# A change to a kernel

A Trainium2 kernel in Tile for eight cores. Each change is traced through the code before it is run; then its result is given, and at the end why.

## The inputs

From the reference program:

~~~python
kernel_name = 'mk_perceiver_d1_seqx_r4_47c91e'
~~~

The reference program's inputs, by name, type and shape, before any split over the cores:

~~~text
x: bfloat16 [64, 32, 512]
ctx_1024: bfloat16 [64, 257, 256]
L0_xattn_Wq: bfloat16 [512, 2048]
L0_xattn_Wk: bfloat16 [256, 2048]
L0_xattn_Wv: bfloat16 [256, 2048]
L0_xattn_Wo: bfloat16 [2048, 512]
L0_xattn_gq: bfloat16 [128]
L0_xattn_gk: bfloat16 [128]
L0_attn_key: bfloat16 [2, 512, 512]
L0_attn_value: bfloat16 [2, 512, 512]
L0_attn_Wqkv: bfloat16 [1536, 512]
L0_attn_Wproj: bfloat16 [512, 512]
L0_attn_bproj: bfloat16 [512]
L0_ffn_gate_w: bfloat16 [8, 512]
L0_ffn_gate_b: bfloat16 [8]
L0_ffn_bias: bfloat16 [8]
L0_ffn_w1: bfloat16 [8, 352, 512]
L0_ffn_b1: bfloat16 [8, 352]
L0_ffn_w2: bfloat16 [8, 512, 352]
L0_ffn_b2: bfloat16 [8, 512]
~~~

## The kernel

This version passes the check below.

~~~python
import concourse.bass as bass
from concourse import mybir
from concourse.masks import make_identity
from concourse.kernels.custom_comms.mesh import (
    tile_mesh_allgather_device,
    tile_mesh_alltoall_device,
)
F32 = mybir.dt.float32
BF = mybir.dt.bfloat16
I32 = mybir.dt.int32
AF = mybir.ActivationFunctionType
OP = mybir.AluOpType
AX = mybir.AxisListType
ET = mybir.EngineType
GROUPS = [list(range(8))]
BIG = 3.0e38
def input_shard_spec():
    return {}
def kernel(tc, ins, outs):
    nc = tc.nc
    P = 128
    NB, SQ, T, C, D, H = 8, 32, 257, 256, 512, 16
    EPS = 1e-5
    x, ctx = ins["x"], ins["ctx_1024"]
    out = outs[0]
    ORDERED = {ET.PE, ET.Activation, ET.DVE, ET.SP, ET.Pool}
    with (
        tc.sbuf_pool(name="const", bufs=1) as cpool,
        tc.sbuf_pool(name="wts", bufs=1) as wpool,
        tc.sbuf_pool(name="act", bufs=1) as apool,
        tc.sbuf_pool(name="work", bufs=2) as work,
        tc.sbuf_pool(name="small", bufs=5) as small,
        tc.psum_pool(name="psk", bufs=3) as psk,
        tc.psum_pool(name="psm", bufs=2) as psm,
        tc.manual_schedule(engines=ORDERED),
    ):
        wk = wpool.tile([P, 2, 2048], BF, name="wk", tag="s8")
        wq = wpool.tile([P, 4, 2048], BF, name="wq", tag="s1")
        qs = wpool.tile([P, H, 256], BF, name="qs", tag="s2b")
        sqq = wpool.tile([P, NB, H, SQ], BF, name="sqq", tag="s2c")
        wpp = wpool.tile([P, 2, 4, 512], BF, name="wpp", tag="s2a")
        wpn = apool.tile([P, 4, 512], BF, name="wpn", tag="oT")
        wp = wpool.tile([P, 2, 4, 4, P], BF, name="wp")
        ctxn = wpool.tile([P, NB, 2, C], BF, name="ctxn", tag="cn")
        ctx3 = wpool.tile([P, NB, C], BF, name="ctx3")
        wv = wpool.tile([P, 2, 2048], BF, name="wv")
        xs = apool.tile([P, 2, D], BF, name="xs")
        sm = cpool.tile([16, 896], BF, name="sm")
        smT = cpool.tile([P, 7, 16], BF, name="smT")
        gcol = cpool.tile([P, 2], BF, name="gcol")
        ident = cpool.tile([P, P], BF, name="ident")
        ones = cpool.tile([P, 32], BF, name="ones")
        bp = wpool.tile([P, D], BF, name="bp")
        b2p = wpool.tile([P, D], BF, name="b2p")
        gb = wpool.tile([P, 2, 8], BF, name="gb")
        gbs = wpool.tile([P, 8], F32, name="gbs")
        gqk = cpool.tile([P, 1], F32, name="gqk")
        def bases(eng):
            pid = eng.partition_id()
            par = pid // 4
            quad = pid % 4
            return [par * 16 + quad * 4, quad * 4 - par * 16 + 17]
        ctxf = ctx[:, :, :].rearrange("b t c -> (b t) c")
        ctxr = ctx[:, :, :].rearrange("(i r) t c -> r i t c", r=32)
        xf_ = x[:, :, :].rearrange("b q d -> (b q) d")
        def pos(b):
            t, p = b // 4, b % 4
            i = p // 2 if t == 0 else 1 - p // 2
            return t, p, i, p % 2
        OFF = [0] * 4 + [15] * 4
        ctxTt = {}
        def load_ctxT(b):
            t, p, i, cl = pos(b)
            ctxTt[b] = wpool.tile([P, 2, 272], BF, name="ctxT", bufs=4)
            r0 = (base[cl] + (32 * i + 2 * t)) * T - OFF[b]
            nc.sync.dma_start_transpose(out=ctxTt[b][:], in_=ctxf[bass.ds(r0, 272), :])
        def cT(b, cc):
            return ctxTt[b][:, cc, OFF[b] : OFF[b] + T]
        def load_xs(b, eng, bs):
            t, p, i, cl = pos(b)
            r0 = (bs[cl] + (32 * i + 2 * t)) * SQ
            eng.dma_start(out=xs[32 * p : 32 * p + 32, t, :], in_=xf_[bass.ds(r0, 32), :])
        def sidx(b):
            t, p, i, cl = pos(b)
            return 4 * t + 2 * i + cl
        def load_ctxn(t):
            for b in range(4 * t, 4 * t + 4):
                t, p, i, cl = pos(b)
                nc.sync.dma_start(
                    out=ctxn[:, b, :, :],
                    in_=ctxr[bass.ds(base[cl] + 2 * t, 1), i, 0:256, :].rearrange("o (k p) c -> p (o k) c", p=P),
                )
            for cl in range(2):
                nc.sync.dma_start(
                    out=ctx3[0:1, 4 * t : 4 * t + 4, :].rearrange("p (i l) c -> p l i c", l=2)[:, cl],
                    in_=ctxr[bass.ds(base[cl] + 2 * t, 1), :, 256, :],
                )
        wkv = ins["L0_xattn_Wk"][:, :].rearrange("(k p) n -> p k n", p=P)
        wqv = ins["L0_xattn_Wq"][:, :].rearrange("(k p) n -> p k n", p=P)
        def load_wk(eng, j):
            eng.dma_start(out=wk[:, :, 512 * j : 512 * j + 512], in_=wkv[:, :, 512 * j : 512 * j + 512])
        load_wk(nc.scalar, 0)
        nc.scalar.preload_act_table_set("natural_log_exp_and_others")
        base = bases(nc.sync)
        load_ctxT(0)
        for j in range(1, 4):
            load_wk(nc.sync, j)
        for b in range(2):
            load_xs(b, nc.sync, base)
        load_ctxT(1)
        make_identity(nc, ident[:])
        pbase = bases(nc.gpsimd)
        for b in (4, 5, 6, 7, 2, 3):
            load_xs(b, nc.gpsimd, pbase)
        nc.vector.memset(sm[:], 0.0)
        nc.vector.memset(ones[:], 1.0)
        eps_t = cpool.tile([P, 1], F32, name="eps")
        nc.vector.memset(eps_t[:], EPS)
        for i, nm_ in enumerate(("L0_xattn_gq", "L0_xattn_gk")):
            nc.scalar.dma_start(out=gcol[:, i : i + 1], in_=ins[nm_][:].unsqueeze(1))
        def LSM():
            nc.sync.dma_start(out=sm[0:8, 0:512], in_=ins["L0_ffn_gate_w"][:, :])
            nc.sync.dma_start(out=sm[0:8, 512:768], in_=ins["L0_ffn_b1"][:, 0:256])
            nc.sync.dma_start(out=sm[0:8, 768:896], in_=ins["L0_ffn_b1"][:, 224:352])
        def LSMT():
            nc.sync.dma_start_transpose(out=smT[:], in_=sm[:])
        for j in range(4):
            nc.sync.dma_start(out=wq[:, :, 512 * j : 512 * j + 512], in_=wqv[:, :, 512 * j : 512 * j + 512])
        load_ctxT(2)
        load_ctxT(3)
        nc.sync.dma_start(
            out=wpn[:], in_=ins["L0_attn_Wproj"][:, :].rearrange("(a p) n -> p a n", p=P)
        )
        NPB = 2
        pbuf = [apool.tile([P, 4, 384], BF, name=f"pbuf{i}") for i in range(NPB)]
        for i in range(NPB):
            nc.vector.memset(pbuf[i][:, :, 256:384], 0.0)
        nc.vector.memset(b2p[:], 0.0)
        nc.vector.memset(ctx3[:], 0.0)
        def MS():
            for t in range(2):
                nc.gpsimd.memset(a2i[t][:], 0.0)
            nc.gpsimd.memset(combp[:], 0.0)
        warm = psm.tile([P, P], F32, name="warm", tag="m")
        for _ in range(30):
            nc.tensor.matmul(warm[:], lhsT=ident[:], rhs=ident[:], start=True, stop=True)
        sqt, rkt, mnt, smt = {}, {}, {}, {}
        st = {}
        def rsqrt(v, eng):
            y = small.tile([P, 1], F32, name="nry")
            if eng == "act":
                nc.scalar.activation(out=y[:], in_=v, func=AF.Ln, bias=eps_t[:], scale=1.0)
                nc.scalar.activation(out=y[:], in_=y[:], func=AF.Exp, scale=-0.5)
                return y
            a = small.tile([P, 1], F32, name="nra")
            n = small.tile([P, 1], F32, name="nrn")
            t = small.tile([P, 1], F32, name="nrt")
            nc.vector.tensor_scalar(out=a[:], in0=v, scalar1=EPS, scalar2=None, op0=OP.add)
            nc.vector.tensor_scalar(
                out=t[:].bitcast(I32), in0=a[:].bitcast(I32), scalar1=1, scalar2=None,
                op0=OP.logical_shift_right,
            )
            nc.vector.tensor_scalar(out=n[:], in0=a[:], scalar1=-0.5, scalar2=None, op0=OP.mult)
            nc.vector.tensor_scalar(
                out=y[:].bitcast(I32), in0=t[:].bitcast(I32), scalar1=-1.0, scalar2=float(0x5F3759DF),
                op0=OP.mult, op1=OP.add,
            )
            for _ in range(2):
                nc.vector.scalar_tensor_tensor(
                    out=t[:], in0=y[:], scalar=n[:], in1=y[:], op0=OP.mult, op1=OP.mult
                )
                nc.vector.scalar_tensor_tensor(
                    out=y[:], in0=t[:], scalar=1.5, in1=y[:], op0=OP.add, op1=OP.mult
                )
            return y
        def transpose_half(dst, src, eng):
            tp = psm.tile([P, 4, P], BF, name="tp", tag="m")
            for k in range(4):
                nc.tensor.transpose(tp[:, k, :], src[:, k * P : (k + 1) * P], ident[:])
            if eng == "act":
                nc.scalar.copy(out=dst, in_=tp[:])
            else:
                nc.vector.tensor_copy(out=dst, in_=tp[:])
        kbt = {}
        def K(b, hp):
            if hp == 0:
                kbt[b] = apool.tile([P, H, T], BF, name=f"kb{b}", tag=f"kb{b % 3}")
            if hp % 2 == 0:
                sqt[b, hp // 2] = work.tile([P, 4, T], BF, name="sq", bufs=4)
            sq = sqt[b, hp // 2]
            kp = psk.tile([P, 2, 512], F32, name="kp", tag="k")
            for i in range(2):
                h = 2 * hp + i
                for cc in range(2):
                    nc.tensor.matmul(
                        kp[:, i, 0:T], lhsT=wk[:, cc, h * P : (h + 1) * P], rhs=cT(b, cc),
                        start=(cc == 0), stop=(cc == 1),
                    )
            kd = kbt[b][:, 2 * hp : 2 * hp + 2, :]
            if hp in ((0, 4) if b < 7 else (0, 3, 4)):
                nc.vector.tensor_copy(out=kd, in_=kp[:, :, 0:T])
            else:
                nc.scalar.copy(out=kd, in_=kp[:, :, 0:T])
            dst = sq[:, 2 * (hp % 2) : 2 * (hp % 2) + 2, :]
            eng = nc.gpsimd if hp % 2 == 0 and not (b == NB - 1 and hp == 6) else nc.vector
            eng.tensor_tensor(out=dst, in0=kd, in1=kd, op=OP.mult)
        def S(b, gp):
            ss = psk.tile([P, 2, 512], F32, name="ss", tag="k")
            for i in range(2):
                sq = sqt.pop((b, 2 * gp + i))
                for j in range(4):
                    nc.tensor.matmul(
                        ss[32 * j : 32 * j + 32, i, 0:T], lhsT=ones[:, 0:32], rhs=sq[:, j, :],
                        start=True, stop=True, tile_position=(0, 32 * j),
                    )
            rk = work.tile([P, 2, T], F32, name="rk", bufs=5)
            nc.scalar.activation(out=rk[:], in_=ss[:, :, 0:T], func=AF.Ln, bias=eps_t[:], scale=1.0 / 128.0)
            st["rk", b, gp] = rk
            for i in range(2):
                rkt[b, 2 * gp + i] = rk[:, i, :]
        def S2(b, gp):
            rk = st["rk", b, gp]
            nc.scalar.activation(out=rk[:], in_=rk[:], func=AF.Exp, scale=-0.5)
        def Cc(b, g):
            if b == NB - 1:
                if g % 2 == 0:
                    st["sp7"] = psk.tile([P, 2, 512], F32, name="sp7", tag="k")
                sp = st["sp7"][:, g % 2, :]
            else:
                sp = psm.tile([P, 512], F32, name="sp", tag="m")[:]
            for j in range(4):
                h = 4 * g + j
                nc.tensor.matmul(
                    sp[32 * j : 32 * j + 32, 0:T], lhsT=qs[:, h, b * SQ : (b + 1) * SQ], rhs=kbt[b][:, h, :],
                    start=True, stop=True, tile_position=(0, 32 * j),
                )
            if g == 0:
                mnt[b] = small.tile([P, 4], F32, name="mn", bufs=4)
                smt[b] = small.tile([P, 4], F32, name="sme", bufs=4)
            st["sp", b, g] = sp
            if b < NB - 1:
                Cr(b, g)
        def Cr(b, g):
            sp = st["sp", b, g]
            rk = rkt[b, g]
            nc.vector.tensor_tensor_reduce(
                out=rk, in0=sp[:, 0:T], in1=rk, scale=rq[:, b * 4 + g : b * 4 + g + 1], scalar=-BIG,
                op0=OP.mult, op1=OP.max, accum_out=mnt[b][:, g : g + 1],
            )
            if g % 2 == 1 or b == NB - 1:
                m2 = mnt[b][:, g - 1 : g + 1] if b < NB - 1 else mnt[b][:, g : g + 1]
                nc.vector.tensor_scalar(out=m2, in0=m2, scalar1=-1.0, scalar2=None, op0=OP.mult)
        def E(b, g):
            rk = rkt.pop((b, g))
            pb_ = pbuf[b % NPB]
            nc.scalar.activation(
                out=pb_[:, g, 0:T], in_=rk, func=AF.Exp, bias=mnt[b][:, g : g + 1], scale=1.0,
                accum_out=smt[b][:, g : g + 1],
            )
        def F(b, g2):
            pb_ = pbuf[b % NPB]
            s2 = smt[b][:, 2 * g2 : 2 * g2 + 2]
            nc.vector.reciprocal(out=s2, in_=s2)
            for g in (2 * g2, 2 * g2 + 1):
                nc.vector.tensor_scalar(
                    out=pb_[:, g, 0:258], in0=pb_[:, g, 0:258], scalar1=smt[b][:, g : g + 1], scalar2=None,
                    op0=OP.mult,
                )
        pTt, avTt = {}, {}
        def Tr(b, parts=(0, 1, 2, 3)):
            if b not in pTt:
                pTt[b] = work.tile([P, 12, P], BF, name="pT")
            lo, hi = parts[0], parts[-1] + 1
            nc.sync.dma_start_transpose(
                out=pTt[b][:, 3 * lo : 3 * hi, :], in_=pbuf[b % NPB][:, lo:hi, :].rearrange("p g t -> p (g t)")
            )
        def TrP(g2):
            if g2 == 0:
                pTt[7] = work.tile([P, 12, P], BF, name="pT")
                st["tpP"] = psk.tile([P, 16, P], BF, name="tpP", tag="k")
            tpP = st["tpP"]
            for i in range(6):
                g, c = 2 * g2 + i // 3, i % 3
                nc.tensor.transpose(
                    tpP[:, 8 * g2 + i, :], pbuf[7 % NPB][:, g, c * P : (c + 1) * P], ident[:]
                )
        def TrPe(g2):
            tpP = st["tpP"]
            cp = nc.vector.tensor_copy if g2 == 0 else nc.scalar.copy
            cp(out=pTt[7][:, 6 * g2 : 6 * g2 + 6, :], in_=tpP[:, 8 * g2 : 8 * g2 + 6, :])
        def V(b, cc):
            if b % 4 == 0 and cc == 0:
                avTt[b // 4] = apool.tile([P, 2, H, P], BF, name="avT")
            avT = avTt[b // 4]
            pTv = pTt[b][:].rearrange("p (g c) n -> p g c n", c=3)
            if b == NB - 1:
                if cc == 0:
                    st["avp"] = psk.tile([P, 2, 512], F32, name="avp7", tag="k")
                ap_ = st["avp"][:, cc, :]
            else:
                ap_ = psm.tile([P, 512], F32, name="avp", tag="m")[:]
            for ch in range(3):
                lw = ctxn[:, b, ch, cc * P : (cc + 1) * P] if ch < 2 else ctx3[:, sidx(b), cc * P : (cc + 1) * P]
                nc.tensor.matmul(
                    ap_.rearrange("p (g n) -> p g n", g=4), lhsT=lw, rhs=pTv[:, :, ch, :],
                    start=(ch == 0), stop=(ch == 2),
                )
            st["avq", b, cc] = ap_
            if b < 5:
                Ve(b, cc)
        def Ve(b, cc):
            avT, ap_ = avTt[b // 4], st["avq", b, cc]
            cp = nc.scalar.copy if b == NB - 1 and cc == 0 else nc.vector.tensor_copy
            cp(
                out=avT[:, cc, :, (b % 4) * SQ : (b % 4 + 1) * SQ],
                in_=ap_.rearrange("p (h q) -> p h q", h=H),
            )
        xT = work.tile([P, 4, 256], BF, name="xT", tag="t2", bufs=3)
        rq = apool.tile([P, 32], F32, name="rq")
        def LN1(t):
            st_ = small.tile([P, 6], F32, name="lnst")
            nc.vector.bn_stats(out=st_[:], in_=xs[:, t, :])
            mv = small.tile([P, 2], F32, name="lnmv")
            nc.vector.bn_aggr(out=mv[:], in_=st_[:])
            st["mv1", t] = mv
        def LN1b(t):
            mv = st["mv1", t]
            rs = rsqrt(mv[:, 1:2], "act")
            xn = work.tile([P, D], BF, name="xn", tag="t1", bufs=5)
            nc.vector.tensor_scalar(
                out=xn[:], in0=xs[:, t, :], scalar1=mv[:, 0:1], scalar2=rs[:], op0=OP.subtract, op1=OP.mult
            )
            st["ln1", t] = xn
        def LT1(t):
            transpose_half(xT[:, :, t * P : (t + 1) * P], st["ln1", t], "dve")
        def GQK():
            nc.vector.tensor_scalar(
                out=gqk[:], in0=gcol[:, 0:1], scalar1=float(128.0**-0.5), scalar2=None, op0=OP.mult
            )
            nc.vector.tensor_tensor(out=gqk[:], in0=gqk[:], in1=gcol[:, 1:2], op=OP.mult)
        def Q(hp):
            qp_ = psm.tile([P, 2, 256], F32, name="qps", tag="m")
            for i in range(2):
                h = 2 * hp + i
                for k in range(4):
                    nc.tensor.matmul(
                        qp_[:, i, :], lhsT=wq[:, k, h * P : (h + 1) * P], rhs=xT[:, k, :],
                        start=(k == 0), stop=(k == 3),
                    )
            nc.scalar.copy(out=qs[:, 2 * hp : 2 * hp + 2, :], in_=qp_[:])
            src = qs[:, 2 * hp : 2 * hp + 2, :].rearrange("p h (b q) -> p h b q", b=NB)
            nc.vector.tensor_tensor(
                out=sqq[:, :, 2 * hp : 2 * hp + 2, :].rearrange("p b h q -> p h b q"),
                in0=src, in1=src, op=OP.mult,
            )
            nc.vector.tensor_scalar(
                out=qs[:, 2 * hp : 2 * hp + 2, :], in0=qs[:, 2 * hp : 2 * hp + 2, :], scalar1=gqk[:],
                scalar2=None, op0=OP.mult,
            )
        def RQ():
            rqp = psm.tile([P, 32], F32, name="rqp", tag="m")
            for b in range(NB):
                for g in range(4):
                    nc.tensor.matmul(
                        rqp[:, b * 4 + g : b * 4 + g + 1], lhsT=sqq[:, b, 4 * g : 4 * g + 4, :],
                        rhs=ones[:, 0:1], start=True, stop=True,
                    )
            nc.scalar.activation(out=rq[:], in_=rqp[:], func=AF.Ln, bias=eps_t[:], scale=1.0 / 128.0)
            nc.scalar.activation(out=rq[:], in_=rq[:], func=AF.Exp, scale=-0.5)
        x1 = apool.tile([P, 2, D], F32, name="x1")
        x2 = apool.tile([P, 2, D], F32, name="x2")
        a2i = [apool.tile([P, 8, P], BF, name=f"a2i{t}") for t in range(2)]
        wts = {}
        def WV(hf, h4):
            if h4 == 0:
                st["oT", hf] = apool.tile([P, H, P], BF, name="oT")
            oT, avT = st["oT", hf], avTt[hf]
            op_ = psm.tile([P, 4, P], F32, name="op", tag="m")
            for i in range(4):
                h = 4 * h4 + i
                for cc in range(2):
                    nc.tensor.matmul(
                        op_[:, i, :], lhsT=wv[:, cc, h * P : (h + 1) * P], rhs=avT[:, cc, h, :],
                        start=(cc == 0), stop=(cc == 1),
                    )
            if hf == 0:
                nc.vector.tensor_copy(out=oT[:, 4 * h4 : 4 * h4 + 4, :], in_=op_[:])
            else:
                nc.scalar.copy(out=oT[:, 4 * h4 : 4 * h4 + 4, :], in_=op_[:])
        def WO(hf, h4):
            if h4 == 0:
                st["xo", hf] = psk.tile([P, 2, 512], F32, name="xo", tag="k")[:, 0, :]
            xo, wo = st["xo", hf], wts["wo"]
            for h in range(4 * h4, 4 * h4 + 4):
                nc.tensor.matmul(xo, lhsT=st["oT", hf][:, h, :], rhs=wo[:, h, :], start=(h == 0), stop=(h == 15))
        def X1(hf):
            nc.vector.tensor_tensor(out=x1[:, hf, :], in0=st["xo", hf], in1=xs[:, hf, :], op=OP.add)
        def X1s(hf):
            st_ = small.tile([P, 6], F32, name="lnst")
            nc.vector.bn_stats(out=st_[:], in_=x1[:, hf, :])
            mv = small.tile([P, 2], F32, name="lnmv")
            nc.vector.bn_aggr(out=mv[:], in_=st_[:])
            st["mv2", hf] = mv
        def X1b(hf):
            mv = st["mv2", hf]
            rs = rsqrt(mv[:, 1:2], "act")
            xn = work.tile([P, D], BF, name="xn", tag="t1", bufs=5)
            nc.vector.tensor_scalar(
                out=xn[:], in0=x1[:, hf, :], scalar1=mv[:, 0:1], scalar2=rs[:], op0=OP.subtract, op1=OP.mult
            )
            st["xn", hf] = xn
        def TR2(hf):
            xT2 = work.tile([P, 4, P], BF, name="xT2", tag="t1", bufs=5)
            transpose_half(xT2[:], st["xn", hf], "act")
            st["xT2", hf] = xT2
        def QK(hf, w):
            if w == 0:
                st["qkT", hf] = work.tile([P, 2, 4, P], BF, name="qkT", tag="t2", bufs=3)
            qkT, xT2 = st["qkT", hf], st["xT2", hf]
            if hf == 0:
                if w == 0:
                    st["qkp"] = psk.tile([P, 2, 4, P], F32, name="qkp", tag="k")
                qkp = st["qkp"][:, w]
            else:
                qkp = psm.tile([P, 4, P], F32, name="qkp", tag="m")[:]
            for g in range(4):
                for k in range(4):
                    nc.tensor.matmul(
                        qkp[:, g, :], lhsT=wts["wqkv"][:, g, w, k, :], rhs=xT2[:, k, :],
                        start=(k == 0), stop=(k == 3),
                    )
            st["qkp", hf, w] = qkp
            if hf == 1:
                QKe(hf, w)
        def QKe(hf, w):
            nc.scalar.copy(out=st["qkT", hf][:, w, :, :], in_=st["qkp", hf, w])
        def VV(hf):
            vp = psm.tile([P, 512], F32, name="vp", tag="m")
            for k in range(4):
                nc.tensor.matmul(
                    vp[:].rearrange("p (g n) -> p g n", g=4), lhsT=st["xT2", hf][:, k, :], rhs=wts["wqkv"][:, :, 2, k, :],
                    start=(k == 0), stop=(k == 3),
                )
            vs = work.tile([P, H, SQ], BF, name="vs", tag="t1", bufs=5)
            nc.scalar.copy(out=vs[:], in_=vp[:].rearrange("p (h n) -> p h n", h=H))
            st["vs", hf] = vs
        def SA(hf, i2):
            qkT = st["qkT", hf]
            if i2 == 0:
                st["e", hf] = work.tile([P, 4, 4, 32], F32, name="e", tag="t2", bufs=3)
            e = st["e", hf]
            sa = psk.tile([P, 2, 512], F32, name="sa", tag="k")
            for g in range(4):
                for ii in range(2):
                    i = 2 * i2 + ii
                    for b4 in range(4):
                        nc.tensor.matmul(
                            sa[32 * b4 : 32 * b4 + 32, ii, 32 * g : 32 * g + 32],
                            lhsT=qkT[32 * i : 32 * i + 32, 0, g, 32 * b4 : 32 * b4 + 32],
                            rhs=qkT[32 * i : 32 * i + 32, 1, g, 32 * b4 : 32 * b4 + 32],
                            start=True, stop=True, tile_position=(32 * i, 32 * b4),
                        )
            sav = sa[:, :, 0:128].rearrange("p i (g k) -> p i g k", g=4)
            amx = small.tile([P, 2, 4], F32, name="amx")
            nc.vector.tensor_reduce(out=amx[:], in_=sav, axis=AX.X, op=OP.max)
            nc.vector.tensor_tensor(
                out=e[:, 2 * i2 : 2 * i2 + 2, :, :], in0=sav,
                in1=amx[:].unsqueeze(3).to_broadcast([P, 2, 4, 32]), op=OP.subtract,
            )
        def SM(hf):
            e = st["e", hf]
            pa = work.tile([P, 4, 4, 32], F32, name="pa", tag="t2", bufs=3)
            asm = small.tile([P, 16], F32, name="asm")
            pan = work.tile([P, 16, 32], BF, name="pan", tag="t1", bufs=5)
            paT = work.tile([P, 16, 32], BF, name="paT", tag="t1", bufs=5)
            for i2 in range(2):
                sl = slice(2 * i2, 2 * i2 + 2)
                nc.scalar.activation(out=pa[:, sl], in_=e[:, sl], func=AF.Exp, scale=float(32.0**-0.5))
            if hf == 1:
                nc.scalar.preload_act_table_set("silu_and_others")
            st["pa", hf], st["asm", hf], st["pan", hf], st["paT", hf] = pa, asm, pan, paT
        def SMn(hf):
            pa, asm, pan, paT = st["pa", hf], st["asm", hf], st["pan", hf], st["paT", hf]
            for i2 in range(2):
                sl = slice(8 * i2, 8 * i2 + 8)
                pv = pa[:].rearrange("p i g k -> p (i g) k")[:, sl, :]
                nc.vector.tensor_reduce(out=asm[:, sl], in_=pv, axis=AX.X, op=OP.add)
                nc.vector.reciprocal(out=asm[:, sl], in_=asm[:, sl])
                nc.vector.tensor_tensor(
                    out=pan[:, sl, :], in0=pv, in1=asm[:, sl].unsqueeze(2).to_broadcast([P, 8, 32]), op=OP.mult
                )
                nc.vector.transpose(
                    out=paT[:, sl, :].rearrange("p a q -> p (a q)"),
                    in_=pan[:, sl, :].rearrange("p a q -> p (a q)"),
                )
        def AV(hf):
            ca = psk.tile([P, 2, 512], F32, name="ca", tag="k")
            for h in sorted(range(H), key=lambda h: h % 4):
                for p in range(4):
                    t_, p_, i, cl = pos(4 * hf + p)
                    pt = 2 * cl + i
                    hc = h ^ 2 if hf == 1 else h
                    nc.tensor.matmul(
                        ca[32 * pt : 32 * pt + 32, 0, 32 * hc : 32 * hc + 32],
                        lhsT=st["vs", hf][32 * p : 32 * p + 32, h, :],
                        rhs=st["paT", hf][32 * p : 32 * p + 32, (h % 4) * 4 + h // 4, :],
                        start=True, stop=True, tile_position=(32 * p, 32 * pt),
                    )
            for cl in range(2):
                for k1 in range(2):
                    src = ca[64 * cl : 64 * cl + 64, 0, :].rearrange("p (m k c q) -> p m k c q", m=4, k=2, c=2)[
                        :, :, :, k1, :
                    ]
                    dst = a2i[hf][64 * cl : 64 * cl + 64, :, :].rearrange(
                        "p (s m) (k c q) -> p m s k c q", s=2, k=2, c=2
                    )[:, :, cl ^ k1, :, k1, :]
                    if k1 == 0 or hf == 0:
                        nc.vector.tensor_copy(out=dst, in_=src)
                    else:
                        nc.scalar.copy(out=dst, in_=src)
        w1f = ins["L0_ffn_w1"][:, :, :].rearrange("e h d -> (e h) d")
        w2f = ins["L0_ffn_w2"][:, :, :].rearrange("e d h -> (e d) h")
        wov = ins["L0_xattn_Wo"][:, :].rearrange("(k p) n -> p k n", p=P)
        def LW1(s):
            tg = {2: "kb2", 3: "kb0"}.get(s, f"w1T{s}")
            t = (apool if s > 1 else wpool).tile([P, 4, 704], BF, name=f"w1T{s}", tag=tg)
            wts["w1", s] = t
            nc.sync.dma_start_transpose(out=t[:], in_=w1f[704 * s : 704 * s + 704, :])
        def LW2(c, s):
            if s == 0:
                wts["w2", c] = wpool.tile([P, 4096], BF, name=f"w2T{c}", tag=("s2a", "s2c", "s8")[c])
            c0 = (0, 128, 224)[c]
            t = wts["w2", c]
            nc.sync.dma_start_transpose(
                out=t[:, 2048 * s : 2048 * s + 2048].unsqueeze(1), in_=w2f[2048 * s : 2048 * s + 2048, c0 : c0 + P]
            )
        def LWO(k):
            if k == 0:
                wts["wo"] = wpool.tile([P, H, D], BF, name="wo", tag="s1")
            nc.sync.dma_start(out=wts["wo"][:, 4 * k : 4 * k + 4, :], in_=wov[:, 4 * k : 4 * k + 4, :])
        def LQKV():
            wqn = wpool.tile([P, 12, 512], BF, name="wqn", tag="s1")
            src = ins["L0_attn_Wqkv"][:, :].rearrange("(g hh c n) d -> hh c n g d", g=4, hh=4, c=3)
            dst = wqn[:].rearrange("p (g c) d -> p c g d", g=4)
            for hh in range(4):
                for c in range(3):
                    nc.sync.dma_start(out=dst[32 * hh : 32 * hh + 32, c, :, :], in_=src[hh, c])
            wts["wqn"] = wqn
        def LQKV2():
            wqkv = wpool.tile([P, 4, 3, 4, P], BF, name="wqkv")
            for i in range(2):
                nc.sync.dma_start_transpose(
                    out=wqkv[:, 2 * i : 2 * i + 2].rearrange("p g c k n -> p (g c k) n"),
                    in_=wts["wqn"][:, 6 * i : 6 * i + 6, :].rearrange("p a d -> p (a d)"),
                )
            wts["wqkv"] = wqkv
        def LWP(s_, a):
            if True:
                if True:
                    for cl in range(2):
                        xx = (cl + s_) % 2
                        nc.gpsimd.tensor_copy(
                            out=wpp[:, s_, a, :].rearrange("p (m c i n) -> p c m i n", m=4, c=2, i=2)[:, cl],
                            in_=wpn[:, a, :].rearrange("p (i x m n) -> p x m i n", i=2, x=2, m=4)[:, xx],
                        )
        def LWP2():
            for s_ in range(2):
                nc.sync.dma_start_transpose(
                    out=wp[:, s_].rearrange("p a m n -> p (a m) n"),
                    in_=wpp[:, s_].rearrange("p a n -> p (a n)"),
                )
        def LB():
            nc.sync.dma_start(out=bp[:], in_=ins["L0_attn_bproj"][:].partition_broadcast(P))
            nc.sync.dma_start(out=b2p[0:8, :], in_=ins["L0_ffn_b2"][:, :])
            nc.sync.dma_start(out=gb[:, 0, :], in_=ins["L0_ffn_gate_b"][:].partition_broadcast(P))
            nc.sync.dma_start(out=gb[:, 1, :], in_=ins["L0_ffn_bias"][:].partition_broadcast(P))
        def GB():
            nc.vector.tensor_tensor(out=gbs[:], in0=gb[:, 0, :], in1=gb[:, 1, :], op=OP.add)
        def LWV():
            nc.sync.dma_start(out=wv[:], in_=ins["L0_xattn_Wv"][:, :].rearrange("(k p) n -> p k n", p=P))
        b1f = cpool.tile([P, 3, 8], F32, name="b1f")
        def B1():
            nc.vector.tensor_copy(out=b1f[:], in_=smT[:, 4:7, 0:8])
        def BP(hf):
            nc.gpsimd.tensor_tensor(
                out=x2[64:128, 1 - hf, :], in0=x1[64:128, hf, :], in1=bp[64:128, :], op=OP.add
            )
            nc.gpsimd.tensor_tensor(out=x2[0:64, hf, :], in0=x1[0:64, hf, :], in1=bp[0:64, :], op=OP.add)
        guard = cpool.tile([P, 1], BF, name="guard")
        def A2A(o):
            if o == 0:
                for src in (pTt[6][:, 0, 0:1], wts["w1", 3][:, 0, 0:1], wts["w2", 2][:, 4095:4096]):
                    nc.gpsimd.tensor_copy(out=guard[:], in_=src)
            if o == 0:
                lt = apool.tile([P, 4096], BF, name="late0", tag="kb1")
            else:
                lt = wpool.tile([P, 4096], BF, name="late1", tag="s2b")
            st["a2o", o] = lt[:, 0:1024].rearrange("p (r t) -> p r t", r=8)
            st["cb", o] = lt[:, 1024:2048].rearrange("p (e t) -> p e t", e=8)
            st["fin", o] = lt[:, 2048:2560]
            st["xT3", o] = lt[:, 2560:3072].rearrange("p (k t) -> p k t", k=4)
            st["xL3", o] = lt[:, 3072:3584].rearrange("p (k t) -> p k t", k=4)
            tile_mesh_alltoall_device(tc, st["a2o", o], a2i[o][:], replica_groups=GROUPS)
        combp = apool.tile([P, 2, P], BF, name="combp")
        combT = apool.tile([P, 2, P], BF, name="combT")
        def PJ(o):
            xo = psm.tile([P, 512], F32, name="xp", tag="m")
            for r in range(8):
                nc.tensor.matmul(
                    xo[:].rearrange("p (a n) -> p a n", a=4), lhsT=st["a2o", o][:, r, :],
                    rhs=wp[:, r // 4, :, r % 4, :], start=(r == 0), stop=(r == 7),
                )
            st["xp", o] = xo
        def X2(o):
            nc.vector.tensor_tensor(out=x2[:, o, :], in0=st["xp", o][:], in1=x2[:, o, :], op=OP.add)
        def LN3(o):
            src = x2[:, o, :]
            st_ = small.tile([P, 6], F32, name="lnst")
            nc.vector.bn_stats(out=st_[:], in_=src)
            mv = small.tile([P, 2], F32, name="lnmv")
            nc.vector.bn_aggr(out=mv[:], in_=st_[:])
            rs = rsqrt(mv[:, 1:2], "act" if o == 0 else "dve")
            nm = small.tile([P, 1], F32, name="lnnm")
            nc.vector.tensor_scalar(
                out=nm[:], in0=mv[:, 0:1], scalar1=rs[:], scalar2=-1.0, op0=OP.mult, op1=OP.mult
            )
            st["ln3", o] = (mv, rs, nm)
        def LN3b(o):
            src = x2[:, o, :]
            mv, rs, nm = st["ln3", o]
            xh = work.tile([P, D], BF, name="xh", tag="t1", bufs=5)
            nc.scalar.activation(out=xh[:], in_=src, func=AF.Identity, bias=nm[:], scale=rs[:])
            xf = work.tile([P, D], F32, name="xf", tag="t2", bufs=3)
            nc.vector.tensor_scalar(
                out=xf[:], in0=src, scalar1=mv[:, 0:1], scalar2=rs[:], op0=OP.subtract, op1=OP.mult
            )
            st["xh", o], st["xf", o] = xh, xf
        def XL3(o):
            xl = work.tile([P, D], BF, name="xl", tag="t1", bufs=5)
            nc.vector.tensor_tensor(out=xl[:], in0=st["xf", o][:], in1=st["xh", o][:], op=OP.subtract)
            st["xl", o] = xl
        def TR3(o):
            transpose_half(st["xT3", o], st["xh", o], "act")
        def TR3b(o):
            transpose_half(st["xL3", o], st["xl", o], "dve")
        def GT(o):
            gp = psm.tile([P, 8], F32, name="gp", tag="m")
            for k in range(8):
                src = st["xT3", o] if k < 4 else st["xL3", o]
                nc.tensor.matmul(
                    gp[:], lhsT=src[:, k % 4, :], rhs=smT[:, k % 4, 0:8], start=(k == 0), stop=(k == 7)
                )
            gs = small.tile([P, 8], F32, name="gs")
            nc.vector.tensor_tensor(out=gs[:], in0=gp[:], in1=gbs[:], op=OP.add)
            m8 = small.tile([P, 8], F32, name="m8")
            nc.vector.max(out=m8[:], in_=gs[:])
            nm1 = small.tile([P, 1], F32, name="nm1")
            ge = small.tile([P, 8], F32, name="ge")
            nc.vector.tensor_scalar(
                out=nm1[:], in0=m8[:, 0:1], scalar1=m8[:, 1:2], scalar2=-0.5, op0=OP.add, op1=OP.mult
            )
            msk = small.tile([P, 8], F32, name="msk")
            nc.vector.tensor_scalar(
                out=msk[:], in0=gs[:], scalar1=m8[:, 1:2], scalar2=0.5, op0=OP.is_ge, op1=OP.mult
            )
            st["ge", o], st["msk", o], st["gs", o], st["nm1", o] = ge, msk, gs, nm1
        def GTt(o):
            nc.scalar.activation(
                out=st["ge", o][:], in_=st["gs", o][:], func=AF.Tanh, bias=st["nm1", o][:], scale=1.0
            )
        def GT2(o):
            nc.vector.scalar_tensor_tensor(
                out=combp[:, o, 0:8], in0=st["ge", o][:], scalar=1.0, in1=st["msk", o][:],
                op0=OP.add, op1=OP.mult,
            )
        def CB(o):
            ct = psm.tile([P, P], BF, name="ct", tag="m")
            nc.tensor.transpose(ct[:], combp[:, o, :], ident[:])
            nc.scalar.copy(out=combT[:, o, :], in_=ct[:])
            for e4 in range(2):
                cbp = psm.tile([P, 4, P], F32, name="cbp", tag="m")
                for i in range(4):
                    ee = 4 * e4 + i
                    nc.tensor.matmul(
                        cbp[:, i, :], lhsT=combp[:, o, ee : ee + 1].to_broadcast([P, P]), rhs=ident[:],
                        start=True, stop=True,
                    )
                dst = st["cb", o][:, 4 * e4 : 4 * e4 + 4, :]
                if e4 == 0:
                    nc.vector.tensor_copy(out=dst, in_=cbp[:])
                else:
                    nc.scalar.copy(out=dst, in_=cbp[:])
        hms = []
        hsl = []
        def FB(o):
            st["yy", o] = psk.tile([P, 2, 512], F32, name=f"y{o}", tag="k")
            st["y", o] = st["yy", o][:, 0, :]
            cs = slice(0, D) if o == 0 else slice(0, D // 2)
            nc.tensor.matmul(st["y", o][:, cs], lhsT=combT[:, o, :], rhs=b2p[:, cs], start=True, stop=False)
        def FZ(o, ee, eng="dve"):
            zp = psk.tile([P, 3, P], F32, name="zp", tag="k")
            if ee == 0:
                st["hma", o] = wpool.tile([P, 8, 3, P], BF, name=f"hma{o}", tag=("s1", "cn")[o])
            hs = st["hma", o][:, ee]
            for hc, off in enumerate((0, 128, 224)):
                c0_ = (ee % 2) * 352 + off
                for k in range(4):
                    nc.tensor.matmul(
                        zp[:, hc, :], lhsT=wts["w1", ee // 2][:, k, c0_ : c0_ + P], rhs=st["xT3", o][:, k, :],
                        start=(k == 0), stop=(k == 3),
                    )
            for hc in range(3):
                nc.scalar.activation(
                    out=hs[:, hc, :], in_=zp[:, hc, :], func=AF.Silu, bias=b1f[:, hc, ee : ee + 1], scale=1.0
                )
            hsl.append((o, hs, ee, eng))
        def FM():
            o, hs, ee, eng = hsl.pop(0)
            (nc.vector if eng == "dve" else nc.gpsimd).tensor_tensor(
                out=hs, in0=hs, in1=st["cb", o][:, ee, :].unsqueeze(1).to_broadcast([P, 3, P]), op=OP.mult
            )
            hms.append((o, hs, ee))
        def FYc(o, hm, ee, cs):
            for hc in range(3):
                kk = 96 if hc == 1 else P
                nc.tensor.matmul(
                    st["y", o][:, cs], lhsT=hm[0:kk, hc, :],
                    rhs=wts["w2", hc][0:kk, ee * D + cs.start : ee * D + cs.stop],
                    start=False, stop=(ee == 7 and hc == 2),
                )
        def FY():
            o, hm, ee = hms.pop(0)
            FYc(o, hm, ee, slice(0, D) if o == 0 else slice(0, D // 2))
        def FF(o, n, eng="dve"):
            FZ(o, n, eng)
            FM()
            if len(hms) > 1:
                FY()
        def FL():
            while hms:
                FY()
        def FL2():
            cs = slice(D // 2, D)
            st["y", 1] = st["yy", 1][:, 1, :]
            nc.tensor.matmul(st["y", 1][:, cs], lhsT=combT[:, 1, :], rhs=b2p[:, cs], start=True, stop=False)
            for ee in range(8):
                FYc(1, st["hma", 1][:, ee], ee, slice(D // 2, D))
        def FE(o, c0_=0, c1_=D):
            nc.vector.tensor_tensor(
                out=st["fin", o][:, c0_:c1_], in0=st["y", o][:, c0_:c1_], in1=x2[:, o, c0_:c1_], op=OP.add
            )
        outw = out[:, :, :].rearrange("(jm e) q d -> e q jm d", e=4)
        outv = out[:, :, :].rearrange("(j m e) q d -> j e q m d", j=4, e=4)
        def OUT(o, c0_=0, c1_=D):
            w = c1_ - c0_
            if o == 0:
                every = apool.tile([P, 8, w], BF, name="every0", tag="avT")
            else:
                every = wpool.tile([P, 8, w], BF, name=f"every1_{c0_}", tag="s1" if c0_ == 0 else "wv")
            tile_mesh_allgather_device(
                tc, every[:], st["fin", o][:, c0_:c1_], "R p f -> S p R f", replica_groups=GROUPS
            )
            ev_ = every[:].rearrange("p (s m) d -> p s m d", s=2)
            n = 0
            for k2 in range(2):
                e = 2 * k2 if o == 0 else 2 * (1 - k2)
                eng = nc.sync if k2 == 0 or o == 0 else nc.scalar
                eng.dma_start(
                    out=outw[e][:, 8 * o : 8 * o + 8, c0_:c1_], in_=every[64 * k2 : 64 * k2 + 32, :, :]
                )
            for s_ in range(2):
                for k2 in range(2):
                    for k1 in (1,):
                        j = (k1 + s_) % 2 + 2 * o
                        e = (2 * k2 if o == 0 else 2 * (1 - k2)) + k1
                        blk = 32 * (2 * k2 + k1)
                        eng = nc.sync if (n % 2 == 0 or o == 0) else nc.scalar
                        eng.dma_start(out=outv[j, e][:, :, c0_:c1_], in_=ev_[blk : blk + 32, s_, :, :])
                        n += 1
        ev = {}
        def at(t, fn, *a):
            ev.setdefault(t, []).append((fn, a))
        kb = [8 * b for b in range(NB)]
        QB = 9
        c0 = QB + 10
        cslot = []
        for b in range(NB):
            for g2 in range(2):
                t = kb[b] + ((10, 14) if b < 5 else (9, 12) if b == 5 else (8, 11.5))[g2]
                lo = c0 if not cslot else cslot[-1] + 2
                cslot.append(max(t, lo))
        tr = [cslot[2 * b + 1] + 4 for b in range(NB)]
        at(0.5, LN1, 1)
        at(2.5, LN1b, 1)
        at(2.05, LN1, 0)
        at(3.6, LN1b, 0)
        at(5.1, LT1, 1)
        at(6.2, LT1, 0)
        at(12, MS)
        at(8.6, GQK)
        at(10, LSM)
        at(17.6, LSMT)
        at(24, B1)
        at(0, load_ctxn, 0)
        at(0, LWV)
        at(0, load_ctxn, 1)
        at(0, LW1, 0)
        at(0, LW1, 1)
        for i in range(8):
            at(9.5 + i, LWP, i // 4, i % 4)
        at(10, load_ctxT, 4)
        at(28.3, LQKV)
        at(34.5, LQKV2)
        at(36, LB)
        at(17, load_ctxT, 5)
        at(17.5, LWP2)
        at(26, load_ctxT, 6)
        at(34, load_ctxT, 7)
        at(52, GB)
        for b in range(NB):
            for hp in range(8):
                at(kb[b] + hp, K, b, hp)
        for hp in range(8):
            at(QB + hp, Q, hp)
        at(QB + 9, RQ)
        for b in range(NB):
            for g2, so in enumerate((6, 10 if b < 5 else 9 if b < 7 else 8)):
                at(kb[b] + so + (1.3 if b + g2 == 0 else 0), S, b, g2)
                at(kb[b] + so + (2 if b + g2 == 0 else 1 if b < 7 or g2 == 0 else 0.4), S2, b, g2)
            for g in range(4):
                cs = cslot[2 * b + g // 2]
                if b == NB - 1:
                    at(64.1 if g < 2 else 64.5, Cc, b, g)
                    at(64.55, Cr, b, g)
                    at(64.6 if g < 2 else 64.72, E, b, g)
                    if g % 2 == 1:
                        at((64.7, 64.73)[g // 2], F, b, g // 2)
                        at((64.75, 64.752)[g // 2], TrP, g // 2)
                    continue
                at(cs + 0.01, Cc, b, g)
                at(cs + (2 + g % 2 if b < 6 else 1.2 + 0.6 * (g % 2)), E, b, g)
                if g % 2 == 1:
                    at(cs + (3.5 if b < 6 else 2.2), F, b, g // 2)
            if b < NB - 1:
                at(tr[b], Tr, b)
        tr[6], tr[7] = 61.8, 66
        vt = [tr[b] + 6 for b in range(NB)]
        vt[0], vt[1], vt[3], vt[4], vt[5] = 32, 36, 47.3, 55.2, 62.1
        vt[6], vt[7] = 64.59, 67
        for b in range(NB):
            at(vt[b], V, b, 0)
            at(vt[b] + (1 if b < 4 else 0.005), V, b, 1)
        for k in range(4):
            at(42.3, LWO, k)
        at(tr[4] + 0.3, LW2, 0, 0)
        at(tr[4] + 0.3, LW2, 0, 1)
        at(53, LW1, 2)
        at(tr[5] + 0.3, LW2, 1, 0)
        at(tr[5] + 0.3, LW2, 1, 1)
        at(60.2, LW1, 3)
        at(65.9, LW2, 2, 0)
        at(65.9, LW2, 2, 1)
        for h4 in range(4):
            at((50.3, 53.3, 53.6, 54.3)[h4], WV, 0, h4)
            at((52.5, 54.4, 55.1, 55.8)[h4], WO, 0, h4)
        at(56.8, X1, 0)
        at(60.4, X1s, 0)
        at(60.5, BP, 0)
        at(62, X1b, 0)
        at(64.58, TR2, 0)
        at(64.753, TrPe, 0)
        at(64.753, TrPe, 1)
        at(64.756, QKe, 0, 0)
        at(64.756, QKe, 0, 1)
        at(63.5, Ve, 5, 0)
        at(63.5, Ve, 5, 1)
        at(67.006, Ve, 7, 0)
        at(67.007, Ve, 7, 1)
        at(64.6, QK, 0, 0)
        at(64.754, QK, 0, 1)
        at(64.9, Ve, 6, 0)
        at(64.9, Ve, 6, 1)
        at(67.02, VV, 0)
        at(67.1, SA, 0, 0)
        at(67.1, SA, 0, 1)
        at(68.3, SM, 0)
        at(68.3, SMn, 0)
        h1 = 68
        for h4 in range(4):
            at(h1 + h4, WV, 1, h4)
            at(h1 + h4 + 1.5, WO, 1, h4)
        at(h1 + 2.7, AV, 0)
        at(h1 + 3.3, A2A, 0)
        FMn = lambda n: [(FM,)] * n
        FYn = lambda n: [(FY,)] * n
        seq = [
            (X1, 1), (X1s, 1), (BP, 1), (PJ, 0), (X1b, 1), (X2, 0), (TR2, 1), (LN3, 0), (QK, 1, 0), (QK, 1, 1), (LN3b, 0), (VV, 1),
            (XL3, 0), (SA, 1, 0), (SA, 1, 1), (TR3, 0), (SM, 1), (TR3b, 0), (FZ, 0, 0), (SMn, 1), (FZ, 0, 1), (GT, 0),
            (FZ, 0, 2), (FZ, 0, 3), (GTt, 0), (AV, 1), (A2A, 1), (GT2, 0), (FZ, 0, 4), (FZ, 0, 5), (CB, 0), *FMn(3),
            (FZ, 0, 6), *FMn(3), (PJ, 1), (FZ, 0, 7), (X2, 1), (FB, 0), *FYn(3), (LN3, 1), *FYn(1), (LN3b, 1),
            *FYn(1), (TR3, 1), (XL3, 1), *FMn(2), *FYn(1), (TR3b, 1), (FZ, 1, 0), (GT, 1), (GTt, 1), (FZ, 1, 1), (GT2, 1), *FYn(1),
            (CB, 1), (FZ, 1, 2), *FMn(3), *FYn(1), (FE, 0), (OUT, 0), (FZ, 1, 3), (FB, 1), *FMn(1), (FZ, 1, 4), *FYn(2),
            *FMn(1), (FZ, 1, 5), *FYn(1), *FMn(1), (FZ, 1, 6), *FYn(1), *FMn(1), (FZ, 1, 7), *FYn(1), *FMn(1), *FYn(3),
            (FE, 1, 0, D // 2), (FL2,), (OUT, 1, 0, D // 2), (FE, 1, D // 2, D), (OUT, 1, D // 2, D),
        ]
        for n, (fn, *a) in enumerate(seq):
            at(h1 + 5.5 + 0.01 * n, fn, *a)
        for t in sorted(ev):
            for fn, a in ev[t]:
                fn(*a)
~~~

## The check

Each version is built for the chip and then run in the instruction-level simulator with its race detector on. The run must end, and the outputs must be finite and agree with the reference within bounds. A version can fail by a data race, a semaphore race, a deadlock, NaN or inf, wrong values, a read of memory that it has not written, or a refusal by the build. The simulator fills memory that was never written with NaN and refuses most reads of bytes that still belong to an earlier tile. Tile gives a tile its slot at its first write; tiles of one tag take their slots in the order in which the code first writes them, while other ready work may be reordered; a deadlock over slots is found when the kernel is built. The race detector takes semaphore waits and drains, with what follows from them, as order. Queue order serves between TensorE's matmuls and transposes, except in the row-tile case below; on another engine it does not order a compute instruction's write after an earlier compute instruction's read, whatever the distance. It also counts as data races, when nothing orders them, two engines on one PSUM bank and 32-partition quadrant, reads included; two matmuls from different row tiles of one tiling mode into one bank and quadrant; and two Pool instructions in which different Q7 cores both read or both write the same 16 partitions, the cores being counted from each operand's start partition. A wait on an engine's compute instruction covers its earlier compute instructions. Most reads of SBUF or PSUM bytes last written under another tensor's name are refused, padding included.

## Change 1, to the kernel above

~~~diff
--- before.py
+++ after.py
@@ -30,6 +30,7 @@
         tc.sbuf_pool(name="act", bufs=1) as apool,
         tc.sbuf_pool(name="work", bufs=2) as work,
         tc.sbuf_pool(name="small", bufs=5) as small,
+        tc.tile_pool(name="dram", bufs=2, space=bass.MemoryType.DRAM) as dpool,
         tc.psum_pool(name="psk", bufs=3) as psk,
         tc.psum_pool(name="psm", bufs=2) as psm,
         tc.manual_schedule(engines=ORDERED),
@@ -42,7 +43,8 @@
         wpn = apool.tile([P, 4, 512], BF, name="wpn", tag="oT")
         wp = wpool.tile([P, 2, 4, 4, P], BF, name="wp")
         ctxn = wpool.tile([P, NB, 2, C], BF, name="ctxn", tag="cn")
-        ctx3 = wpool.tile([P, NB, C], BF, name="ctx3")
+        ctx3 = wpool.tile([P, C], BF, name="ctx3")
+        c256 = cpool.tile([P, NB, 2], F32, name="c256")
         wv = wpool.tile([P, 2, 2048], BF, name="wv")
         xs = apool.tile([P, 2, D], BF, name="xs")
         sm = cpool.tile([16, 896], BF, name="sm")
@@ -80,9 +82,6 @@
             t, p, i, cl = pos(b)
             r0 = (bs[cl] + (32 * i + 2 * t)) * SQ
             eng.dma_start(out=xs[32 * p : 32 * p + 32, t, :], in_=xf_[bass.ds(r0, 32), :])
-        def sidx(b):
-            t, p, i, cl = pos(b)
-            return 4 * t + 2 * i + cl
         def load_ctxn(t):
             for b in range(4 * t, 4 * t + 4):
                 t, p, i, cl = pos(b)
@@ -90,11 +89,8 @@
                     out=ctxn[:, b, :, :],
                     in_=ctxr[bass.ds(base[cl] + 2 * t, 1), i, 0:256, :].rearrange("o (k p) c -> p (o k) c", p=P),
                 )
-            for cl in range(2):
-                nc.sync.dma_start(
-                    out=ctx3[0:1, 4 * t : 4 * t + 4, :].rearrange("p (i l) c -> p l i c", l=2)[:, cl],
-                    in_=ctxr[bass.ds(base[cl] + 2 * t, 1), :, 256, :],
-                )
+            if t == 1:
+                nc.sync.dma_start(out=ctx3[0:1, :], in_=ctxr[bass.ds(base[1] + 2, 1), 0, 256, :])
         wkv = ins["L0_xattn_Wk"][:, :].rearrange("(k p) n -> p k n", p=P)
         wqv = ins["L0_xattn_Wq"][:, :].rearrange("(k p) n -> p k n", p=P)
         def load_wk(eng, j):
@@ -299,21 +295,41 @@
                 ap_ = st["avp"][:, cc, :]
             else:
                 ap_ = psm.tile([P, 512], F32, name="avp", tag="m")[:]
-            for ch in range(3):
-                lw = ctxn[:, b, ch, cc * P : (cc + 1) * P] if ch < 2 else ctx3[:, sidx(b), cc * P : (cc + 1) * P]
+            nch = 3 if b == NB - 1 else 2
+            for ch in range(nch):
+                lw = ctxn[:, b, ch, cc * P : (cc + 1) * P] if ch < 2 else ctx3[:, cc * P : (cc + 1) * P]
                 nc.tensor.matmul(
                     ap_.rearrange("p (g n) -> p g n", g=4), lhsT=lw, rhs=pTv[:, :, ch, :],
-                    start=(ch == 0), stop=(ch == 2),
+                    start=(ch == 0), stop=(ch == nch - 1),
                 )
             st["avq", b, cc] = ap_
             if b < 5:
                 Ve(b, cc)
         def Ve(b, cc):
             avT, ap_ = avTt[b // 4], st["avq", b, cc]
-            cp = nc.scalar.copy if b == NB - 1 and cc == 0 else nc.vector.tensor_copy
-            cp(
-                out=avT[:, cc, :, (b % 4) * SQ : (b % 4 + 1) * SQ],
-                in_=ap_.rearrange("p (h q) -> p h q", h=H),
+            dst = avT[:, cc, :, (b % 4) * SQ : (b % 4 + 1) * SQ]
+            src = ap_.rearrange("p (h q) -> p h q", h=H)
+            if b < NB - 1:
+                nc.vector.scalar_tensor_tensor(
+                    out=dst, in0=pbc[b][:].rearrange("p g (j q) -> p (g j) q", q=SQ), scalar=c256[:, b, cc : cc + 1],
+                    in1=src, op0=OP.mult, op1=OP.add,
+                )
+            elif cc == 0:
+                nc.scalar.copy(out=dst, in_=src)
+            else:
+                nc.vector.tensor_copy(out=dst, in_=src)
+        pbc = {}
+        def C256(b):
+            nc.gpsimd.tensor_copy(out=c256[:, b, :], in_=ctxTt[b][:, :, OFF[b] + 256])
+        def PB(b):
+            row = pTt[b][0:1].rearrange("p (g c) n -> p g c n", c=3)[:, :, 2, :]
+            dr = dpool.tile([1, 512], BF, name="plast")
+            nc.sync.dma_start(out=dr[:].rearrange("o (g n) -> o g n", g=4), in_=row)
+            st["plast", b] = dr
+        def PB2(b):
+            pbc[b] = work.tile([P, 4, P], BF, name="pbc")
+            nc.sync.dma_start(
+                out=pbc[b][:].rearrange("p g n -> p (g n)"), in_=st["plast", b][0, :].partition_broadcast(P)
             )
         xT = work.tile([P, 4, 256], BF, name="xT", tag="t2", bufs=3)
         rq = apool.tile([P, 32], F32, name="rq")
@@ -786,7 +802,7 @@
         cslot = []
         for b in range(NB):
             for g2 in range(2):
-                t = kb[b] + ((10, 14) if b < 5 else (9, 12) if b == 5 else (8, 11.5))[g2]
+                t = kb[b] + ((10, 14) if b < 5 else (9, 12) if b == 5 else (8, 10.9))[g2]
                 lo = c0 if not cslot else cslot[-1] + 2
                 cslot.append(max(t, lo))
         tr = [cslot[2 * b + 1] + 4 for b in range(NB)]
@@ -794,13 +810,13 @@
         at(2.5, LN1b, 1)
         at(2.05, LN1, 0)
         at(3.6, LN1b, 0)
-        at(5.1, LT1, 1)
-        at(6.2, LT1, 0)
+        at(8.2, LT1, 1)
+        at(8.5, LT1, 0)
         at(12, MS)
         at(8.6, GQK)
         at(10, LSM)
         at(17.6, LSMT)
-        at(24, B1)
+        at(40, B1)
         at(0, load_ctxn, 0)
         at(0, LWV)
         at(0, load_ctxn, 1)
@@ -847,6 +863,10 @@
         vt = [tr[b] + 6 for b in range(NB)]
         vt[0], vt[1], vt[3], vt[4], vt[5] = 32, 36, 47.3, 55.2, 62.1
         vt[6], vt[7] = 64.59, 67
+        for b in range(NB - 1):
+            at(63.2 if b == 6 else tr[b] + 2.6, PB, b)
+            at(64.4 if b == 6 else tr[b] + 4.8, PB2, b)
+            at(kb[b] + 1.5, C256, b)
         for b in range(NB):
             at(vt[b], V, b, 0)
             at(vt[b] + (1 if b < 4 else 0.005), V, b, 1)
~~~

### Trace

1. The hunks in order.
   - A DRAM pool `dpool` with `bufs=2` is added.
   - `ctx3` shrinks from `[P, NB, C]` to `[P, C]`, and `c256` `[P, NB, 2]` F32 is new.
   - `sidx` is removed.
   - `load_ctxn` loads one row of `ctx3`, only at t=1.
   - `V` runs two chunks for b<7 and three for b=7. `Ve` adds the missing token with `scalar_tensor_tensor`.
   - `C256`, `PB` and `PB2` are new, with tags `plast` (DRAM) and `pbc` (work, 2 slots).
   - The second score slot of batches 6 and 7 moves from 11.5 to 10.9.
   - `LT1` moves to 8.2 and 8.5, and `B1` to 40. The new calls are scheduled.

2. Space per partition. `ctx3` goes from 4096 to 512 bytes, `c256` takes 64, and `pbc` takes 2 × 1024 = 2048. The sum is 3584 − 2112 = 1472 bytes less. `plast` lies in DRAM. No space fault arises.

3. Is the `ctx3` row the right one? For b=7, `pos` gives t=1, p=3, i = 1 − 1 = 0, cl=1. The old source was `base[cl] + 2 * t`, i, token 256. The new one is `base[1] + 2`, index 0, token 256: the same row. The result is `[1, 256]`, matching `ctx3[0:1, :]`. The other 127 partitions come from `nc.vector.memset(ctx3[:], 0.0)`, written in code before any event. `V` for b=7 slices `ctx3[:, cc * P : (cc + 1) * P]`, `[128, 128]`, all written. `sidx` was used only in `V`, and that use is gone.

4. Does the split keep the sum? The third chunk held token 256 in partition 0 and zeros elsewhere, because `pbuf` columns 257 to 383 were cleared and `F` only scales up to 258. Its contribution to channel c, column (g, n), is ctx[256, c] × pT[0, 3g+2, n].
   - `row` takes `pTt[b][0:1]` viewed as `p g c n`, c=2: `[1, 4, 128]`, exactly those values after normalisation.
   - `plast` holds them at 128g + n, and `partition_broadcast(P)` copies the 512 to every partition of `pbc`.
   - `p g (j q) -> p (g j) q` merges strides 128 and 32 into head 4g+j, step 32: `[128, 16, 32]`, like `src` (`h q`) and `dst`.
   - The operation is in0 × scalar + in1, which is the missing term.

5. Is `c256` the matching scalar? `cT` reads token t at `OFF[b] + t`, with channel 128·cc + p on partition p. `C256` reads column `OFF[b] + 256`: 256 for b<4 and 271 for b=4 to 6, inside the 272 columns. Source and output are both `[P, 2]`. `c256[:, b, cc : cc + 1]` is therefore ctx[256, 128cc + p].

6. Operand legality. `C256` is a Pool copy from SBUF to SBUF, so PSUM is not touched by Pool. Its full 128-partition operands start at partition 0, so each Q7 core keeps its own 16. The new DVE instruction has one PSUM tensor, one SBUF tensor and an SBUF fp32 pointer scalar, all starting at partition 0. The Trainium skill's VectorE page describes the hang for two SBUF tensor inputs in different quadrants; here there is only one SBUF tensor. The output `avT` is bf16 in SBUF, so the PSUM narrow-write rule does not apply. `PB` and `PB2` are plain bf16 copies on SP, with neither cast nor PSUM.

7. Timing of slots, by hand. The pairs of `cslot` are (19, 21), (23, 25), (27, 30), (34, 38), (42, 46), (49, 52), (56, 58.9), (64, 66.9). Hence `tr` at the time `Tr` is scheduled is 25, 29, 34, 42, 50, 56, 62.9. Afterwards `tr[6]` becomes 61.8, but `PB` and `PB2` of b=6 use the literals 63.2 and 64.4.
   - `PB`: 27.6, 31.6, 36.6, 44.6, 52.6, 58.6, 63.2. Each follows its `Tr`.
   - `PB2`: 29.8, 33.8, 38.8, 46.8, 54.8, 60.8, 64.4. Each follows its `PB`.
   - `V`: 32, 36, 40, 47.3, 55.2, 62.1, 64.59. `Ve` of 5 is at 63.5 and of 6 at 64.9. Every `Ve` follows its `PB2`.

8. Can a two-slot tag block? It does not by itself close a cycle if the old owner's last access is earlier in code.
   - `pbc`: `PB2`(2) at 38.8 against `Ve`(0) ending at 33; `PB2`(4) at 54.8 against 41; `PB2`(6) at 64.4 against `Ve`(4) near 55.2.
   - `plast`, which lies in DRAM: in code `PB`(2) at 36.6 comes after `PB2`(0) at 29.8, and `PB`(6) at 63.2 after `PB2`(4) at 54.8.
   - `pT`: `Tr`(2) at 34 against `V`(0) at 33 and `PB`(0) at 27.6; `Tr`(6) at 62.9 against `V`(4) at 55.2 and `PB`(4) at 52.6; `TrP`(0) at 64.75 against `V`(5) at 62.1 and `PB`(5) at 58.6.
   - `ctxT`, 4 slots: `C256`(0) at 1.5 before `load_ctxT` 4 at 10; `C256`(1) at 9.5 before 17; `C256`(2) at 17.5 before 26; `C256`(3) at 25.5 before 34.
   
   All releases precede their reuse.

9. Does SP waiting on its own DMAs close a cycle? `PB` waits for the transposing DMA, and `PB2` for `PB`. SP then delays later loads, but every producer of `Tr`(b) stands earlier in code. `load_ctxT` 7 at 34 follows `PB2`(1) at 33.8, which needs only `Tr`(1) at 29 and its inputs. There is no backward edge.

10. Is the DRAM round trip ordered? The Trainium skill's DMA page says two DMAs on one queue are not ordered and that the reader needs the writer's completion semaphore. `plast` is a pool tile and both DMAs name it, so the generated wait covers write then read. The row read of `pTt` holds its slot. No hand-written semaphore is involved.

11. Does the earlier 58.9 slot break anything? `S`(6, 1) at 57 and `S2`(6, 1) at 58 precede `Cc` and `Cr` at 58.91. `E` falls at 60.1 and 60.7, `F` at 61.1, `Tr` at 62.9. `pbuf[0]` was last read by `Tr`(4) at 50. `kb0` is freed at 58.91, before `LW1`(3) at 60.2. The `sp` tiles in `psm` are consumed at once by `Cr`, and `V`(5) takes its two tiles only at 62.1.

12. Moved calls. `LT1` at 8.2 and 8.5 writes both halves of `xT` before `Q`(0) at 9, and no other `m` tile is taken between 5 and 8.2. Its `xn` tiles fit among five `t1` slots. `B1` at 40 follows `LSMT` at 17.6 and precedes the first `FZ` after 73.

13. PSUM groups in `V`. With `nch` 2, start falls on ch 0 and stop on ch 1. With 3, as before. `Ve` reads the bank after the matmuls through the tile dependence, and no second engine reads it. `pTt[7]` is still filled by `TrPe` for all three chunks, and the guard's `pTt[6][:, 0, 0:1]` is still written.

14. Weighing. The riskiest new access is the one-row bounce through `plast` into `pbc`. It closes on `in_=st["plast", b][0, :].partition_broadcast(P)`, which reads the tile that `PB` wrote, and on `PB2` preceding each `Ve`. No fault was met in values, slots, order or legality. A residual doubt is the builder's tracking of a DRAM tile through its broadcast view. The forecast is a pass.

Verdict before the run: it passes the check (chance of passing: 88 in 100).

### Result

The version passed the check.

## Why change 1 passed

A near version deadlocked:

~~~text
concourse.bass_interp.DeadlockException: Deadlock detected!
Tile ctxT_378 (needed by I-379, InstDmaTransposeAnt from kernel.py::77) is waiting for a slot of tag 'ctxT' (without tag= or offset=, a tile's tag is its name) of pool 'wts' (bufs=4); all of that tag's slots are held by ctxT_143, ctxT_150, ctxT_174, ctxT_176.
Tile sp_795 (needed by I-796, InstMatmult from kernel.py::228) is waiting for a slot of tag 'm' of pool 'psm' (bufs=2); all of that tag's slots are held by sp_748, sp_754.
If the tiles on a line above must be live at the same time, raise bufs= for their tag or give some of them another tag.
[cut]
~~~

From that version to this one:

~~~diff
--- before.py
+++ after.py
@@ -31,4 +31,5 @@
         tc.sbuf_pool(name="work", bufs=2) as work,
         tc.sbuf_pool(name="small", bufs=5) as small,
+        tc.tile_pool(name="dram", bufs=2, space=bass.MemoryType.DRAM) as dpool,
         tc.psum_pool(name="psk", bufs=3) as psk,
         tc.psum_pool(name="psm", bufs=2) as psm,
@@ -319,9 +320,16 @@
                 nc.vector.tensor_copy(out=dst, in_=src)
         pbc = {}
+        def C256(b):
+            nc.gpsimd.tensor_copy(out=c256[:, b, :], in_=ctxTt[b][:, :, OFF[b] + 256])
         def PB(b):
+            row = pTt[b][0:1].rearrange("p (g c) n -> p g c n", c=3)[:, :, 2, :]
+            dr = dpool.tile([1, 512], BF, name="plast")
+            nc.sync.dma_start(out=dr[:].rearrange("o (g n) -> o g n", g=4), in_=row)
+            st["plast", b] = dr
+        def PB2(b):
             pbc[b] = work.tile([P, 4, P], BF, name="pbc")
-            nc.gpsimd.tensor_copy(out=c256[:, b, :], in_=ctxTt[b][:, :, OFF[b] + 256])
-            row = pTt[b][0:1].rearrange("p (g c) n -> p g c n", c=3)[:, :, 2, :]
-            nc.sync.dma_start(out=pbc[b][:], in_=row.to_broadcast([P, 4, P]))
+            nc.sync.dma_start(
+                out=pbc[b][:].rearrange("p g n -> p (g n)"), in_=st["plast", b][0, :].partition_broadcast(P)
+            )
         xT = work.tile([P, 4, 256], BF, name="xT", tag="t2", bufs=3)
         rq = apool.tile([P, 32], F32, name="rq")
@@ -809,5 +817,5 @@
         at(10, LSM)
         at(17.6, LSMT)
-        at(24, B1)
+        at(40, B1)
         at(0, load_ctxn, 0)
         at(0, LWV)
@@ -857,5 +865,7 @@
         vt[6], vt[7] = 64.59, 67
         for b in range(NB - 1):
-            at(tr[b] + 2.6, PB, b)
+            at(63.2 if b == 6 else tr[b] + 2.6, PB, b)
+            at(64.4 if b == 6 else tr[b] + 4.8, PB2, b)
+            at(kb[b] + 1.5, C256, b)
         for b in range(NB):
             at(vt[b], V, b, 0)
~~~

The place most easily broken was the `ctxT` slot: `C256` adds a late reader to tiles that `load_ctxT` must recycle. `at(kb[b] + 1.5, C256, b)` keeps it right: C256(0) to C256(3) come at 1.5, 9.5, 17.5 and 25.5, before loads 4 to 7 at 10, 17, 26 and 34. The last K of those batches, at 7, 15, 23 and 31, also precedes them.

The near version did that copy inside `PB`, at 27.6 for batch 0. The message shows I-379, a DMA transpose, waiting with all four `ctxT` slots held; that is load 4 at 10. The cut message names no full cycle; the likely one is: load 4 stalls SP before `LSMT` at 17.6; `B1` at 24 stalls DVE waiting for `smT`; K(3, 0)'s DVE copy at 24, registered after `B1`, stalls; its Pool square stalls; the Pool copy at 27.6 never runs, so the slot is never freed. The `sp` line fits a stalled DVE: Cr never frees the two `m` slots.

`at(40, B1)` removes the DVE link. In the starting kernel `B1` at 24 was harmless, since K(0, 7) at 7 was the last reader. The deciding rule, that a tile's slot frees only after its last reader while each engine keeps code order, comes from the message and `tc.manual_schedule(engines=ORDERED)`.

On a chip. No chip run of this version is shown, and a pass in the simulator leaves that open.

The trace in hindsight. The step that decided it is 8: it lists the four `C256` times against the four `load_ctxT` times, the very pairs the near version broke, and its numbers recount correctly. Step 9 supports it by finding no backward edge on SP. Step 12 places `B1` after `LSMT` but does not say that the move takes a DVE wait off the chain. The result settles the doubt of step 14 about tracking a DRAM tile through its broadcast view, as far as the simulator goes.

To carry over. When a change adds a reader to a tile of a recycled tag in a manually ordered kernel, place that reader in code before the load that reuses the slot, and follow what the stalled queue holds up on the other engines.
